# A change to a kernel

A Trainium2 kernel in raw Bass. Each change is traced through the code before it is run; then its result is given, and at the end why.

## The inputs

From the reference program:

~~~python
kernel_name = 'mk_flamingo_gated_d1_seqx_r2_65f1e9'
~~~

The reference program's inputs, by name, type and shape:

~~~text
x: float32 [8, 512, 512]
ctx_1024: float32 [8, 512, 512]
g_xattn: float32 [1]
g_ffn: float32 [1]
L0_xattn_w_igate: float32 [4, 1536]
L0_xattn_b_igate: float32 [4]
L0_xattn_w_fgate: float32 [4, 1536]
L0_xattn_b_fgate: float32 [4]
L0_xattn_ln_weight: float32 [512]
L0_ffn_Wg: float32 [8, 512]
L0_ffn_W1: float32 [8, 512, 2048]
L0_ffn_b1: float32 [8, 2048]
L0_ffn_W2: float32 [8, 2048, 512]
L0_ffn_b2: float32 [8, 512]
~~~

## The kernel

This version passes the check below. Parts that the changes do not touch are left out, as marked.

~~~python
from contextlib import ExitStack
import concourse.bass as bass
from concourse import mybir
F32 = mybir.dt.float32
F32R = mybir.dt.float32r
I32 = mybir.dt.int32
BF16 = mybir.dt.bfloat16
ALU = mybir.AluOpType
ACT = mybir.ActivationFunctionType
AX = mybir.AxisListType
P = 128
B, S, D = 8, 512, 512
NH = 4
DH = D // NH
ST = S // P
KT = D // P
E = 8
HID = 2048
HT = HID // P
TOK = B * S
TT = TOK // P
TOPK = 2
CAP = int(round(TOPK * TOK * 1.05 / E))
HI = -(-CAP // P)
RT = 2 * -(-CAP // (2 * HI))
CT = 3
NC = HI // CT
CW = CT * RT
assert HI == CT * NC and CW <= 512 and CAP <= HI * RT
PAD = P
NQ = TOPK * TT
LN_EPS = 1e-5
NORM_EPS = 1e-6
SCORE_SCALE = float(DH) ** -0.5
VW = DH + 2
GR = 2 * NH
# ... lines 37 to 43 stand in the diff
class Chain:
    def __init__(self, engine, signal, turn=0, per_turn=0):
        self.engine, self.sem, self.turn, self.per_turn, self.n = engine, signal, turn, per_turn, 0
# ... lines 47 to 52 left out
def build(nc, x, ctx_in, g_xattn, g_ffn, w_ig, b_ig, w_fg, b_fg, ln_w, w_router, w1, b1, w2, b2, out):
    x_rows = x.rearrange("b (t p) d -> b p t d", p=P)
    ctx_rows = ctx_in.rearrange("b (t p) (h c) -> b t p h c", p=P, h=NH)
    xn_dram = nc.dram_tensor("xn_rows", (TOK + PAD, D), F32, kind="Internal").ap()
    prob_dram = nc.dram_tensor("prob_rows", (TOK + PAD, E), F32, kind="Internal").ap()
    maxima_dram = nc.dram_tensor("maxima_rows", (B, NH * S), F32, kind="Internal").ap()
    out_rows = out[0:TOK, :].rearrange("(b t p) d -> b p t d", b=B, p=P)
    xn_rows = xn_dram[0:TOK, :].rearrange("(b t p) d -> b p t d", b=B, p=P)
    stack = ExitStack()
    with stack:
        def sb(name, shape, dt=F32, where=stack):
            return where.enter_context(nc.sbuf_tensor(name, shape, dt))
        def sem(name):
            return stack.enter_context(nc.semaphore(name))
        PS = stack.enter_context(nc.psum_tensor("PS", [P, 8, 512], F32))
        ident = sb("ident", [P, P])
        b1_all = sb("b1_all", [P, E * HT])
        slot_row = sb("slot_row", [P, E * HI], I32)
# ... lines 71 to 74 left out
        a_mem = ExitStack()
        ones = sb("ones", [P, S], F32, a_mem)
        iota_e = sb("iota_e", [P, E], F32, a_mem)
        iota_p = sb("iota_p", [P, P], F32, a_mem)
        token = sb("token", [P, NQ], F32, a_mem)
        slot_at = sb("slot_at", [P, E * HI], F32, a_mem)
# ... lines 81 to 85 left out
        chosen = sb("chosen", [P, TT, TOPK, E], BF16, a_mem)
        picked = sb("picked", [P, TT // 2, TOPK, E], F32, a_mem)
        carry = sb("carry", [P, TOPK * E], F32, a_mem)
# ... lines 89 to 96 stand in the diff
        tanh_x = sb("tanh_x", [P, 1], F32, a_mem)
        wrouter = sb("wrouter", [P, KT, QUAD], F32, a_mem)
        wgate = sb("wgate", [P, 2 * KT, QUAD], F32, a_mem)
        fold = sb("fold", [P, GR], F32, a_mem)
        g_rows = sb("g_rows", [P, S], F32, a_mem)
        gvec = sb("gvec", [P, D], F32, a_mem)
# ... lines 103 to 112 left out
        small = [sb(f"small{k}", [P, 10, ST * NH], F32, a_mem) for k in range(3)]
        heads = [sb(f"heads{p}", [P, ST, NH, VW], F32, a_mem) for p in range(2)]
        x_back = [sb(f"x_back{p}", [P, ST, D], F32, a_mem) for p in range(2)]
        xn = sb("xn", [P, ST, D], F32, a_mem)
        xnT = sb("xnT", [P, KT, S], F32, a_mem)
        x_front = sb("x_front", [P, ST, D], F32, a_mem)
        qn = sb("qn", [P, ST, D], F32, a_mem)
# ... lines 120 to 141 left out
        w_hi = sb("w_hi", [P, HT, 2 * D], F32R)
        w_lo = sb("w_lo", [P, HT, 2 * D], F32R)
# ... lines 144 to 159 left out
        back_turned = sem("back_turned")
# ... lines 161 to 185 left out
        xn_made = sem("xn_made")
# ... lines 187 to 189 left out
        xn_stored = sem("xn_stored")
# ... lines 191 to 200 left out
        choice_made = sem("choice_made")
        ranks_made = sem("ranks_made")
        carry_made = sem("carry_made")
# ... lines 204 to 210 stand in the diff
        w_upper = sem("w_upper")
        w_ready = sem("w_ready")
        row_in = [sem(f"row_in{i}") for i in range(3)]
# ... lines 214 to 229 left out
        V, A, G, T = nc.vector, nc.scalar, nc.gpsimd, nc.tensor
        N_CONST = 9
        TURN, GATE, SCORE, HEAD = 0, 2, 3, 6
        places = PS[:, HEAD:HEAD + 2, :].rearrange("p b (s c) -> p (b s) c", s=2)
        head_ps = places[:, :, 0:VW]
        gates_ps = PS[:, GATE, 0:ST * GR].rearrange("p (t g) -> p t g", t=ST)
        sums_ps = PS[:, GATE, 32:32 + ST * NH].rearrange("p (t h) -> p t h", t=ST)
        max_ps = PS[:, GATE, 64:64 + ST * NH].rearrange("p (t h) -> p t h", t=ST)
        logit_ps = PS[:, TURN + 1, 0:ST * E].rearrange("p (t e) -> p t e", t=ST)
        def back_ps(t, spread):
            return PS[:, (GATE, SCORE, SCORE + 1, SCORE + 2)[t] if spread else GATE, :]
# ... lines 241 to 244 left out
        score_ps = [PS[:, SCORE, 0:S], PS[:, SCORE + 1, 0:S - P], PS[:, SCORE + 2, 0:S - 2 * P],
                    PS[:, SCORE + 1, S - P:S]]
        def near(b, step):
            return (b[0], b[1] + step)
        def at(b, each, more):
            return b[0] * (2 * each) + (b[1] * each + more)
        def at_own(b, each, more):
# ... lines 252 to 258 stand in the diff
        def rank_ps(g):
            n = (GROUPS[g][1] - GROUPS[g][0]) * ST
            return PS[:, RANKS[g], 0:(n + 1) * TOPK * E].rearrange("p (t c) -> p t c", c=TOPK * E)
        def in_slot(b, n):
            return isinstance(b[0], int) and b[1] == n
        def there(b):
            return not isinstance(b[0], int) or 0 <= b[1] < B
        YB, HB, XB = 0, 3, 6
        STEPS = NC * HT
        TURN_AT = {c * HT + 7 + 2 * t: CT * c + t for c in range(NC) for t in range(CT)}
        AHEAD = 2
        def turns_of(n, last):
            m = TURN_AT.get(n)
            return [] if m is None or (last and m >= HI - CT) else [m]
# ... lines 273 to 275 left out
        from_start = [rows_free, y_taken, y_ready, x1_made, xn_made, *x1_stored, back_turned, back_copied, logits_made, logits_copied]
# ... lines 277 to 279 left out
        def wait_past(eng, signal, value):
            if not isinstance(value, int) or value > 0:
                eng.wait_ge(signal, value)
        def wait_apart(eng, signal, value):
            if isinstance(value, int):
                return wait_past(eng, signal, value)
            eng.wait_ge(signal, value)
            eng.sem_inc(passed, 1)
        def wait_step(eng, e, n):
            c, j = divmod(n, HT)
            if j == HT - 1:
                eng.wait_ge(y_tile, e * HI + CT * (c + 1))
            else:
                eng.wait_ge(y_step, e * (NC * (HT - 1)) + (c * (HT - 1) + j + 1))
        def w_at(j):
            return HT - 1 - j
        def raw_w1(j):
            return raw[:, (j // 2) % 2, 0:2 * D].rearrange("p (k c) -> p k c", k=KT)[:, :, (j % 2) * P:(j % 2 + 1) * P]
        def raw_w2(j):
            return raw[:, (j // 2) % 2, (2 + j % 2) * D:(3 + j % 2) * D]
        block = stack.enter_context(nc.Block())
        @block.sync
        def _(sp):
# ... lines 303 to 310 left out
            def load_back(b):
                p = b[1] % 2
                wait_apart(sp, xn_made, START + at(b, 1, -1))
                wait_apart(sp, x1_stored[p], START + at_own(b, 16, 0))
                sp.dma_start(x_back[p][:, :, :], x_rows[number(b)]).then_inc(x_back_in[p], 16)
# ... lines 316 to 324 left out
            def store_x1(b):
                p = b[1] % 2
                wait_apart(sp, x1_made, START + at(b, 1, 1))
                sp.dma_start(out_rows[number(b)], x_back[p][:, :, :]).then_inc(x1_stored[p], 16)
            def store_xn(b):
                wait_apart(sp, xn_made, START + at(b, 1, 1))
                sp.dma_start(xn_rows[number(b)], xn[:, :, :]).then_inc(xn_stored, 16)
# ... lines 332 to 351 left out
            sp.dma_start(xn_dram[TOK:TOK + PAD, :], zeros[:, :]).then_inc(xn_stored, 16)
            sp.dma_start(out[TOK:TOK + PAD, :], zeros[:, :]).then_inc(pad_stored, 16)
            sp.dma_start(prob_dram[TOK:TOK + PAD, :], zeros[:, 0:E]).then_inc(prob_stored, 16)
            for b in range(-1, 2):
                slot((0, b))
            with sp.Fori(0, (B - 4) // 2) as i:
                slot((i, 2))
                slot((i, 3))
            for b in range(B - 2, B):
                slot((0, b))
            def load_weights(e, g, wait):
                if wait is not None:
                    wait_apart(sp, w_ready, wait)
                sp.dma_start(raw[:, g % 2, 0:2 * D].rearrange("p (k c) -> p k c", k=KT),
                             w1[e].rearrange("(k p) n -> p k n", p=P)[:, :, 2 * g * P:(2 * g + 2) * P]).then_inc(raw_in[g % 2], 16)
                sp.dma_start(raw[:, g % 2, 2 * D:4 * D].rearrange("p (j n) -> p j n", j=2),
                             w2[e, 2 * g * P:(2 * g + 2) * P, :].rearrange("(j p) n -> p j n", p=P)).then_inc(raw_in[g % 2], 16)
            store_x1(near(LAST_BATCH, -1))
            load_back(LAST_BATCH)
            store_xn(near(LAST_BATCH, -1))
            for g in range(HT // 2):
                if g == HT // 4:
                    store_x1(LAST_BATCH)
                    store_xn(LAST_BATCH)
                load_weights(0, g, None if g < 2 else 2 * (g - 1))
                if g == 5:
                    sp.wait_ge(prob_made, 1)
                    sp.dma_start(prob_dram[0:TOK, :].rearrange("(t p) e -> p t e", p=P), logits[:, :, :]).then_inc(prob_stored, 16)
            def load_b2(e):
                wait_apart(sp, y_taken, START + e * HI)
                sp.dma_start(b2_row[:, :], b2[e].partition_broadcast(P)).then_inc(b2_in, 16)
            with sp.Fori(0, E - 1) as e:
                load_b2(e)
                for g in range(HT // 2):
                    load_weights(e + 1, g, e * HT + (HT + 2 * (g - 1)))
            load_b2(E - 1)
            sp.wait_ge(y_added, 16 * HI * E)
            for p in range(2):
                sp.wait_ge(x1_stored[p], START + 16 * (B // 2))
            sp.wait_ge(pad_stored, 16)
            sp.wait_ge(xn_stored, 16 * (B + 1))
# ... lines 393 to 395 left out
        def _(pool):
            for s in from_start:
                pool.sem_inc(s, START)
            G.memset(zeros[:, :], 0.0).then_inc(pool_const, 1)
            G.memset(ones[:, :], 1.0).then_inc(pool_const, 1)
            pool.wait_ge(pool_const, 2)
            G.affine_select(out=ident[:, :], in_=ones[:, 0:P], compare_op=ALU.is_equal, fill=0.0, base=0,
# ... lines 403 to 433 left out
            with pool.Fori(0, (B - 4) // 2) as i:
                slot((i, 2))
                slot((i, 3))
            for b in range(B - 2, B):
                slot((0, b))
            def first_rests(tiles):
                for j in tiles:
                    pool.wait_ge(w_upper, j + 1)
                    G.tensor_tensor(w_lo[:, w_at(j), 0:D].rearrange("p (k c) -> p k c", k=KT), raw_w1(j),
# ... lines 443 to 449 stand in the diff
                pool.wait_ge(x1_stored[p], START + 16 * (B // 2))
            pool.wait_ge(pad_stored, 16)
            pool.wait_ge(const_in, 16 * N_CONST)
# ... lines 453 to 458 left out
            def add_rows(e, u, ordered=True):
                wait_apart(pool, y_ready, START + e * HI + (u + 1))
                if u > 0 and ordered:
                    wait_apart(pool, y_added, e * (16 * HI) + 16 * u)
# ... lines 463 to 465 left out
            def gather_prob(rows, c, t):
                G.indirect_dma_start(out=slot_prob[0:RT, c, t, :], out_offset=None, in_=prob_dram[:, :],
                                     in_offset=bass.IndirectOffsetOnAxis(ap=rows[0:RT, :], axis=0)
# ... lines 469 to 474 stand in the diff
                for ring in range(CT):
                    wait_apart(pool, row_in[ring], e * (16 * NC) + 16)
                G.tensor_copy(rows_turn[:, 0:turns], slot_row[:, bass.ds(e * HI + CT, turns)]).then_inc(turn_rows_copied, 1)
                wait_apart(pool, turn_rows_copied, e + 1)
                for c in range(NC):
                    if c < NC - 1 or not last:
                        for m in range(CT * c, CT * c + CT):
                            gather(rows_turn[:, m:m + 1], m % CT, e * HI + (m + 1))
                        if first and c == 0:
                            first_rests(LATER)
# ... lines 485 to 491 left out
                wait_apart(pool, y_added, e * (16 * HI) + 16 * HI)
                pool.sem_inc(rows_free, 1)
            expert(0, False, first=True)
# ... lines 495 to 498 left out
        def _(pe):
# ... lines 500 to 505 left out
            T.transpose(PS[:, SCORE + 2, 0:P], bload[:, :], ident[:, :]).then_inc(weights_turned, 1)
            def turn_front(b, pos):
# ... lines 508 to 513 left out
                if pos == 1 and b[1] >= 3:
                    pe.wait_ge(logits_copied, START + at(b, 1, -3))
# ... lines 516 to 519 left out
            def gate_products(b):
# ... lines 521 to 523 left out
                if b[1] >= 2:
                    pe.wait_ge(back_copied, START + at(b, 4, -8))
# ... lines 526 to 542 left out
            def turn_gates(b):
                pe.wait_ge(cols_made, at(b, 1, 1))
                for t in range(ST):
                    ins = T.transpose(PS[0:NH, GATE, t * P:(t + 1) * P], cols[b[1] % 2][:, t, :], ident[:, :])
                ins.then_inc(rows_made, 1)
            def turn_maxima(b):
                wait_apart(pe, max_made, at(b, 1, 1))
                for t in range(ST):
                    ins = T.transpose(max_ps[:, t, :], g_max[:, t * P:(t + 1) * P], ident[0:NH, 0:NH])
                ins.then_inc(max_turned, 1)
            def scores(b, h):
                p = b[1] % 2
                for place, t in enumerate(SCORE_ORDER):
                    wait_past(pe, scored, at(b, 16, 4 * h + READ[place]))
                    T.matmul(score_ps[t], kT[p][:, h, t * P:(t + 1) * P], qT[p][:, h, t * P:S],
                             start=True, stop=True).then_inc(scores_made, 1)
            def outputs(b, h):
                p = b[1] % 2
                wait_past(pe, head_copied, at(b, 4, h))
                for s in range(ST):
                    pe.wait_ge(scored, at(b, 16, 4 * h + NEEDED[s]))
                    for t in range(s + 1):
                        ins = T.matmul(head_ps[:, s, 0:DH + 1], decay[h % 2][:, t, s * P:(s + 1) * P],
                                       vs[p][:, t, h, 0:DH + 1], start=(t == 0), stop=(t == s))
                ins.then_inc(head_summed, 1)
# ... lines 568 to 574 stand in the diff
                    pe.wait_ge(back_copied, START + at(b, 4, t))
                for k in range(KT):
                    ins = T.transpose(back_ps(t, spread)[:, k * P:(k + 1) * P], xn[:, t, k * P:(k + 1) * P], ident[:, :])
                ins.then_inc(back_turned, 1)
            def router_products(b):
                pe.wait_ge(back_copied, START + at(b, 4, 4))
                pe.wait_ge(front_copied, min(b[1] + 4, B) * 8 if isinstance(b[0], int) else at(b, 8, 32))
                pe.wait_ge(logits_copied, START + at(b, 1, 0))
                for k in range(KT):
                    ins = T.matmul(PS[k * QUAD:(k + 1) * QUAD, TURN + 1, :], wrouter[:, k, :], xnT[:, k, :], start=True, stop=True)
                ins.then_inc(router_summed, 1)
            def turn_logits(b):
                wait_apart(pe, router_copied, at(b, 1, 1))
                for t in range(ST):
                    ins = T.matmul(logit_ps[:, t, :], logit_rows[:, t * P:(t + 1) * P], fold[:, :], start=True, stop=True)
                ins.then_inc(logits_made, 1)
            def ranks(g):
                t0, n = GROUPS[g][0] * ST, (GROUPS[g][1] - GROUPS[g][0]) * ST
                pe.wait_ge(choice_made, g + 1)
                pe.wait_ge(front_copied, 8 * B)
                if g > 0:
                    pe.wait_ge(head_copied, NH * B)
                pe.wait_ge(carry_made, g + 1)
                before = carry[:, :].rearrange("p (o c) -> p o c", o=1).to_broadcast([P, n + 1, TOPK * E])
                T.matmul(rank_ps(g), ident[:, :], before, start=True, stop=False)
                picks = chosen[:, :, :, :].rearrange("p t k e -> p t (k e)")
                T.matmul(rank_ps(g)[:, 0:n, :], upper_b[:, :], picks[:, t0:t0 + n, :], start=False, stop=False)
                for t in range(n):
# ... lines 603 to 617 stand in the diff
                when(b, scores, 0)
                when(front, turn_front, 3)
                when(last, turn_back, 0, spread)
                when(front, turn_front, 4)
                when(front, turn_front, 5)
                when(last, turn_back, 1, spread)
                when(front, turn_front, 6)
                when(front, turn_front, 7)
# ... lines 626 to 640 stand in the diff
                    ranks(0)
                when(b, scores, 2)
                when(front, gate_sums)
                when(ahead, turn_front, 0)
# ... lines 645 to 653 stand in the diff
                when(ahead, turn_front, 2)
            slot((0, -2))
            pe.wait_ge(consts_ready, 1)
            for b in range(-1, 2):
                slot((0, b))
            with pe.Fori(0, (B - 4) // 2) as i:
                slot((i, 2))
# ... lines 661 to 669 stand in the diff
                    wait_apart(pe, x_ready, copied)
                for k in range(KT):
                    ins = T.transpose(PS[:, XB + bank, k * P:k * P + RT], gathered[0:RT, t, k * P:(k + 1) * P], ident[0:RT, 0:RT])
# ... lines 673 to 676 left out
            def first_layer(e, n):
                c, j = n // HT % NC, n % HT
                if j == 0:
                    pe.wait_ge(x_ready, e * HI + CT * (n // HT + 1))
                if n // HT % NC == 0:
                    pe.wait_ge(w_ready, e * HT + (n // STEPS * HT + j + 1))
                if n >= 3:
                    pe.wait_ge(h_upper, e * STEPS + (n - 2))
                for k in range(KT):
                    for a, (w, v) in enumerate(((w_hi, x_hi), (w_hi, x_lo), (w_lo, x_hi))):
                        ins = T.matmul(PS[:, HB + n % 3, 0:CW], w[:, w_at(j), k * P:(k + 1) * P], v[:, c, k, :],
                                       start=(k == 0 and a == 0), stop=(k == KT - 1 and a == 2))
                ins.then_inc(h_summed, 1)
            def expert(e, last):
                def second_layer(n):
                    c, j = divmod(n, HT)
                    pe.wait_ge(h_split, e * STEPS + (n + 1))
                    for t in range(CT):
                        if j == 0:
                            pe.wait_ge(y_taken, START + e * HI + (CT * (c - 1) + t + 1))
# ... lines 697 to 715 left out
        def _(act):
            def seed(kind, b, chain):
# ... lines 718 to 720 left out
                A.activation(small[kind][:, 3, 0:n], small[kind][:, 3, 0:n], ACT.Exp, scale=-0.5).then_inc(seed_made[kind], 1)
            def copy_front(b, pos):
# ... lines 723 to 726 left out
                A.copy(dst, PS[:, TURN + pos % 2, :].rearrange("p (k c) -> p k c", k=KT)).then_inc(front_copied, 1)
            def softplus(b, chain):
                act.wait_ge(abs_made, at(b, 1, 1))
                chain(A.activation(g_t[:, :], g_t[:, :], ACT.Exp, scale=-1.0))
                A.activation(g_t[:, :], g_t[:, :], ACT.Ln, bias=1.0).then_inc(softplus_made, 1)
            def exp_top(b):
                act.wait_ge(top_made, at(b, 1, 1))
                wait_past(act, x1_made, START + at(b, 1, -1))
                A.activation(expneg[b[1] % 2][:, :, :], top_log[b[1] % 2][:, :, :], ACT.Exp, scale=-1.0).then_inc(expneg_made, 1)
            def exponentials(b, h):
# ... lines 737 to 741 left out
                for t in range(ST):
                    ins = A.activation(decay[h % 2][:, t, t * P:S], maxima[p][:, h, t * P:S], ACT.Exp,
                                       bias=cols[p][:, t, h:h + 1], scale=-1.0)
                ins.then_inc(decay_made, 1)
            def copy_head(b, h):
                act.wait_ge(head_summed, at(b, 4, h + 1))
                A.copy(heads[b[1] % 2][:, :, h, 0:DH + 1], head_ps[:, :, 0:DH + 1]).then_inc(head_copied, 1)
            def copy_back(b, t, spread):
                act.wait_ge(back_turned, START + at(b, 4, t + 1))
                if t == 0:
                    act.wait_ge(logits_made, START + at(b, 1, 0))
                A.copy(xnT[:, :, t * P:(t + 1) * P], back_ps(t, spread).rearrange("p (k c) -> p k c", k=KT)).then_inc(back_copied, 1)
            def copy_router(b):
                act.wait_ge(router_summed, at(b, 1, 1))
                act.wait_ge(logits_made, START + at(b, 1, 0))
                A.copy(logit_rows[:, :], PS[:, TURN + 1, :]).then_inc(router_copied, 1)
            def copy_gates(b):
                act.wait_ge(gates_made, at(b, 1, 1))
                A.copy(g_rows[:, :], PS[:, GATE, :]).then_inc(gates_copied, 1)
            def normalise_heads(b, half):
                act.wait_ge(scales_made, at(b, 1, 1))
                hs = heads[b[1] % 2]
                for t in range(half * ST // 2, (half + 1) * ST // 2):
                    for h in range(NH):
                        k = t * NH + h
                        ins = A.activation(hs[:, t, h, 0:DH], hs[:, t, h, 0:DH], ACT.Identity,
                                           bias=small[1][:, 8, k:k + 1], scale=small[1][:, 9, k:k + 1])
                ins.then_inc(heads_normed, 1)
# ... lines 770 to 775 stand in the diff
                when(front, copy_front, 5)
                when(last, copy_back, 1, False)
                when(front, copy_front, 6)
                when(front, copy_front, 7)
                when(last, copy_back, 2, False)
                when(b, exponentials, 1)
                when(back, seed_heads, chain)
                when(last, copy_back, 3, False)
                when(ahead, seed_front, chain)
                when(b, copy_head, 0)
# ... lines 786 to 791 stand in the diff
                when(back, normalise_heads, 1)
                when(b, exponentials, 3)
                when(b, copy_head, 2)
# ... lines 795 to 800 left out
            def seed_front(b, chain):
                seed(0, b, chain)
            def seed_heads(b, chain):
# ... lines 804 to 809 stand in the diff
            act.wait_ge(const_in, 16 * N_CONST)
            A.activation(tanh_x[:, :], tanh_x[:, :], ACT.Tanh)
            A.activation(tanh_f[:, :], tanh_f[:, :], ACT.Tanh).then_inc(tanh_made, 1)
            A.preload_act_table_set("natural_log_exp_and_others")
            for pos in range(3):
                copy_front((0, 0), pos)
            for b in range(-1, 2):
                slot((0, b), fixed)
            with act.Fori(0, (B - 4) // 2) as i:
# ... lines 819 to 822 left out
            for b in range(B - 2, B):
                slot((0, b), fixed)
            def upper_x(c, t, bank, turned):
                act.wait_ge(rows_turned, turned)
                A.copy(x_hi[:, c, :, t * RT:(t + 1) * RT],
                       PS[:, XB + bank, :].rearrange("p (k c) -> p k c", k=KT)[:, :, 0:RT]).then_inc(x_upper, 1)
            def upper_w(j, raw_arrived, free=None):
# ... lines 830 to 834 left out
                A.copy(w_hi[:, w_at(j), 0:D].rearrange("p (k c) -> p k c", k=KT), raw_w1(j))
                A.copy(w_hi[:, w_at(j), D:2 * D], raw_w2(j)).then_inc(w_upper, 1)
            def first_w(tiles):
# ... lines 838 to 861 stand in the diff
            for t in range(CT):
                upper_x(0, t, t % 2, t + 1)
            def hidden(e, n):
                if n % STEPS == 0:
                    if n > 0:
                        act.wait_ge(h_upper, e * STEPS + n)
                    A.copy(b1_now[:, :], b1_all[:, bass.ds(e * HT + n // STEPS * HT, HT)]).then_inc(b1_copied, 1)
# ... lines 869 to 872 left out
                A.activation(h_raw[:, n % 3, :], PS[:, HB + n % 3, 0:CW], ACT.Gelu, bias=b1_now[:, n % HT:n % HT + 1])
                A.activation(h_hi[:, n % 3, :], PS[:, HB + n % 3, 0:CW], ACT.Gelu,
                             bias=b1_now[:, n % HT:n % HT + 1]).then_inc(h_upper, 1)
            def expert(e, last, first=False):
                def next_w(j):
                    upper_w(j, e * 128 + (128 + 32 * (j // 4 + 1)), (e, STEPS - HT + j))
                for n in range(AHEAD, STEPS if last else STEPS + AHEAD):
                    hidden(e, n)
                    if first and n - AHEAD < len(LATER):
                        first_w(LATER[n - AHEAD:n - AHEAD + 1])
                    for m in turns_of(n - AHEAD, last):
                        upper_x(*x_place(m), (m + 1) % 2, e * HI + (CT + m + 1))
# ... lines 885 to 895 left out
        def _(dve):
            link = Chain(dve, v_setup)
            V_SLOT = 23
            def newton(kind, b, n, chain):
                v, y, w = (small[kind][:, k, 0:n] for k in (2, 3, 4))
                dve.wait_ge(seed_made[kind], at(b, 1, 1))
                chain(V.scalar_tensor_tensor(w, v, -0.5, y, ALU.mult, ALU.mult))
                chain(V.tensor_tensor(w, w, y, ALU.mult))
                chain(V.scalar_tensor_tensor(y, w, 1.5, y, ALU.add, ALU.mult))
            def row_stats(kind, src, chain):
# ... lines 906 to 908 left out
                dve.sem_inc(passed, 1)
# ... lines 910 to 913 left out
                V.tensor_scalar(small[kind][:, 2, 0:ST], small[kind][:, 1, 0:ST], LN_EPS, None, ALU.add).then_inc(var_made[kind], 1)
# ... lines 915 to 925 left out
            def gates_first(b, chain):
                dve.wait_ge(gates_turned, at(b, 1, 1))
                bias = gate_bias[:, :].rearrange("p (o g) -> p o g", o=1).to_broadcast([P, ST, GR])
                chain(V.tensor_tensor(g_pre[:, :, :], gates_ps, bias, ALU.add))
                f = g_pre[:, :, 0:NH]
                V.scalar_tensor_tensor(g_t[:, :, :], f, -1.0, f, ALU.mult, ALU.max).then_inc(abs_made, 1)
# ... lines 932 to 935 left out
            def gate_columns(b):
# ... lines 937 to 939 left out
                V.tensor_tensor(cols[b[1] % 2][:, :, :], g_pre[:, :, NH:GR], sums_ps, ALU.subtract).then_inc(cols_made, 1)
            def gate_maxima(b):
                dve.wait_ge(rows_made, at(b, 1, 1))
                wait_past(dve, max_out, at(b, 16, 0))
                V.tensor_tensor_scan(g_max[:, :], ones[0:NH, :], PS[0:NH, GATE, :], LOWEST, ALU.mult, ALU.max).then_inc(max_made, 1)
# ... lines 945 to 949 left out
            def weigh(b, h):
                dve.wait_ge(decay_masked, at(b, 4, h + 1))
                for place, t in enumerate(SCORE_ORDER):
                    dve.wait_ge(scores_made, at(b, 16, 4 * h + MADE[place]))
                    d = decay[h % 2][:, t, t * P:S]
                    V.scalar_tensor_tensor(d, score_ps[t], SCORE_SCALE, d, ALU.mult, ALU.mult).then_inc(scored, 1)
# ... lines 956 to 984 left out
            def back_norm(b, chain):
                newton(1, b, NHT, chain)
                chain(V.tensor_tensor(head_plane(9), head_plane(3), head_plane(5), ALU.mult))
                V.scalar_tensor_tensor(head_plane(8), head_plane(6), -1.0, head_plane(9), ALU.mult, ALU.mult).then_inc(scales_made, 1)
            def residual(b, half, chain):
# ... lines 990 to 996 left out
                for t in tiles:
                    mine = x_back[b[1] % 2][:, t, :].rearrange("p (h c) -> p h c", h=NH)
# ... lines 999 to 1001 left out
            def second_stats(b, chain):
                dve.wait_ge(x1_made, START + at(b, 1, 1))
                row_stats(2, x_back[b[1] % 2], chain)
            def second_norm(b, chain):
                newton(2, b, ST, chain)
                dve.wait_ge(back_turned, START + at(b, 4, 0))
                dve.wait_ge(xn_stored, at(b, 16, 16))
                for t in range(ST):
                    ins = normalise(2, t, xn, x_back[b[1] % 2])
                ins.then_inc(xn_made, 1)
            def copy_logits(b):
                dve.wait_ge(logits_made, START + at(b, 1, 1))
# ... lines 1014 to 1017 left out
            def select(g, chain):
                t0, n = GROUPS[g][0] * ST, (GROUPS[g][1] - GROUPS[g][0]) * ST
                dve.wait_ge(logits_copied, START + GROUPS[g][1])
                by_rank = rb[:, :, :].rearrange("p a (t k) -> p a t k", k=TOPK)
                first = iota_e[:, :].rearrange("p (o e) -> p o e", o=1).to_broadcast([P, n, E])
                mine, rest = work[:, 0, 0:n, :], work[:, 1, 0:n, :]
                for k in range(TOPK):
# ... lines 1025 to 1030 left out
                    chain(V.tensor_tensor(chosen[:, t0:t0 + n, k, :], first, over_e(place, n), ALU.is_equal))
                    if k == 0:
                        chain(V.scalar_tensor_tensor(rest, chosen[:, t0:t0 + n, 0, :], LOWEST, left, ALU.mult, ALU.add))
                dve.sem_inc(choice_made, 1)
                q0, q1 = TOPK * t0, TOPK * (t0 + n)
                V.tensor_scalar(rb[:, 2, q0:q1], rb[:, 1, q0:q1], -float(HI), float(E * HI), ALU.mult, ALU.add)
            def slots(g, chain):
                t0, n = GROUPS[g][0] * ST, (GROUPS[g][1] - GROUPS[g][0]) * ST
                q0, q1 = TOPK * t0, TOPK * (t0 + n)
                at_q = [rb[:, a, q0:q1] for a in range(8)]
                seconds = rb[:, 3, :].rearrange("p (t k) -> p t k", k=TOPK)[:, t0:t0 + n, 1]
                dve.wait_ge(ranks_made, g + 1)
                V.tensor_copy(carry[:, :], rank_ps(g)[:, n, :]).then_inc(carry_made, 1)
                chain(V.tensor_tensor(picked[:, 0:n, :, :].rearrange("p t k e -> p t (k e)"), rank_ps(g)[:, 0:n, :],
                                      chosen[:, t0:t0 + n, :, :].rearrange("p t k e -> p t (k e)"), ALU.mult))
                chain(V.tensor_reduce(at_q[3], picked[:, 0:n, :, :].rearrange("p t k e -> p (t k) e"), AX.X, ALU.add))
                chain(V.tensor_scalar(at_q[4], at_q[3], float(CAP), DROPPED, ALU.is_ge, ALU.mult))
                chain(V.tensor_tensor(at_q[3], at_q[3], at_q[4], ALU.add))
                chain(V.tensor_scalar(seconds, seconds, -1.0, float(CAP - 1), ALU.mult, ALU.add))
                chain(V.tensor_scalar(at_q[4], at_q[3], 1.0 / RT, 0.5 / RT - 0.5, ALU.mult, ALU.add))
                chain(V.tensor_scalar(at_q[4], at_q[4], ROUND, None, ALU.add))
                chain(V.tensor_scalar(at_q[4], at_q[4], -ROUND, None, ALU.add))
# ... lines 1053 to 1066 stand in the diff
                when(b, weigh, 0)
                when(back, back_stats, chain)
                when(ahead, front_stats, chain)
# ... lines 1070 to 1080 stand in the diff
                when(b, head_stats, 0)
                when(front, gate_logs)
                when(b, weigh, 2)
# ... lines 1084 to 1090 left out
                if in_slot(b, B - 2):
# ... lines 1092 to 1094 left out
                when(back, second_norm, chain)
            slot((0, -2), link)
            dve.wait_ge(weights_turned, 1)
            dve.wait_ge(pool_const, 4)
            link(V.tensor_copy(upper_b[:, :], upper[:, :]))
            link(V.tensor_copy(ones_b[:, :], ones[:, 0:P]))
            V.memset(carry[:, :], 0.0).then_inc(carry_made, 1)
            wt = PS[:, SCORE, 0:3 * KT * GR].rearrange("p (k g) -> p k g", g=GR)
            link(V.tensor_copy(wgate[:, :, 0:GR], wt[:, 0:2 * KT, :]))
            link(V.tensor_tensor(wgate[:, KT:2 * KT, 0:GR], wgate[:, KT:2 * KT, 0:GR], wt[:, 2 * KT:3 * KT, :], ALU.add))
            link(V.tensor_copy(wrouter[:, :, 0:E], PS[:, SCORE + 1, 0:KT * E].rearrange("p (k e) -> p k e", e=E)))
            link(V.tensor_reduce(fold[:, :], ident[:, :].rearrange("p (q g) -> p g q", q=P // QUAD)[:, 0:GR, :], AX.X, ALU.add))
            link(V.tensor_copy(b1_all[:, :], PS[:, SCORE + 2, 0:P]))
            dve.wait_ge(tanh_made, 1)
            link(V.tensor_scalar(gvec[:, :], gvec[:, :], 1.0, tanh_x[:, 0:1], ALU.add, ALU.mult))
            dve.sem_inc(consts_ready, 1)
            dve.wait_ge(consts_ready, 1)
            for b in range(-1, 2):
                slot((0, b), link)
            with dve.Fori(0, (B - 4) // 2) as i:
                chain = Chain(dve, v_chain, i, 2 * V_SLOT)
                slot((i, 2), chain)
                slot((i, 3), chain)
                chain.closed()
            for b in range(B - 2, B):
                slot((0, b), link)
# ... lines 1121 to 1145 stand in the diff
            dve.wait_ge(table_made, 1)
            link(V.tensor_reduce(soft[:, 0, :], logits[:, :, :], AX.X, ALU.max))
            V.tensor_tensor(logits[:, :, :], logits[:, :, :], over_e(soft[:, 0, :], TT), ALU.subtract).then_inc(b_sub, 1)
            dve.wait_ge(b_exp, 1)
            link(V.tensor_reduce(soft[:, 0, :], logits[:, :, :], AX.X, ALU.add))
# ... lines 1151 to 1162 stand in the diff
                                x_hi[:, c, :, t * RT:(t + 1) * RT].bitcast(F32), ALU.subtract).then_inc(x_ready, 1)
            for p in range(2):
                dve.wait_ge(x1_stored[p], START + 16 * (B // 2))
            dve.wait_ge(pad_stored, 16)
            dve.wait_ge(xn_stored, 16 * (B + 1))
            for t in range(CT):
                rest_of_x(0, t, t % 2, t + 1)
            def split_hidden(e, n):
                dve.wait_ge(h_upper, e * STEPS + (n + 1))
                V.tensor_tensor(h_lo[:, n % 3, :], h_raw[:, n % 3, :], h_hi[:, n % 3, :].bitcast(F32), ALU.subtract)\
                    .then_inc(h_split, 1)
            def expert(e, last):
                def take(c):
                    for t in range(CT):
                        u = CT * c + t
                        dve.wait_ge(y_tile, e * HI + (u + 1))
                        if u == 0:
                            dve.wait_ge(b2_in, e * 16 + 16)
                        if c == 0:
                            dve.wait_ge(rows_free, START + e)
                        else:
                            dve.wait_ge(y_added, e * (16 * HI) + 16 * (u - CT + 1))
                        V.tensor_tensor(y_out[0:RT, t, :], PS[0:RT, YB + t, :], b2_row[0:RT, :], ALU.add).then_inc(y_taken, 1)
                def weigh_rows(c):
# ... lines 1187 to 1190 left out
                    for t in range(CT):
                        u = CT * c + t
                        V.tensor_copy(rows_add[t][:, :], slot_row[:, bass.ds(e * HI + u, 1)])
                        dve.wait_ge(y_taken, START + e * HI + (u + 1))
                        V.tensor_scalar(y_out[0:RT, t, :], y_out[0:RT, t, :], weight_now[0:RT, u:u + 1], None,
                                        ALU.mult).then_inc(y_ready, 1)
# ... lines 1197 to 1235 left out
~~~

## The check

Each version is built for the chip and then run in the instruction-level simulator with its race detector on. The run must end, and the outputs must be finite and agree with the reference within bounds. A version can fail by a data race, a semaphore race, a deadlock, NaN or inf, wrong values, a read of memory that it has not written, or a refusal by the build. The simulator fills memory that was never written with NaN and refuses most reads of bytes that still belong to an earlier tile.

## Change 1, to the kernel above

~~~diff
--- before.py
+++ after.py
@@ -37,7 +37,7 @@
 QUAD = 32
 DROPPED = 1000.0 * RT
 LOWEST = -3.0e38
-RING = 8
+PACK, RING = 4, 4
 GROUPS = ((0, 4), (4, 7), (7, 8))
 ROUND = 1.5 * 2 ** 23
 START = 3
@@ -89,8 +89,8 @@
         rb = sb("rb", [P, 8, NQ], F32, a_mem)
         second = sb("second", [P, E * HI], F32, a_mem)
         filled = sb("filled", [P, E * HI], F32, a_mem)
-        one_lo = sb("one_lo", [P, RING, P], F32, a_mem)
-        one_hi = sb("one_hi", [P, RING, E * HI], F32, a_mem)
+        one_lo = sb("one_lo", [P, RING, PACK, P], F32, a_mem)
+        one_hi = sb("one_hi", [P, RING, PACK, E * HI], F32, a_mem)
         zeros = sb("zeros", [P, D], F32, a_mem)
         gate_bias = sb("gate_bias", [P, GR], F32, a_mem)
         not_after = sb("not_after", [P, P], F32, a_mem)
@@ -204,7 +204,11 @@
         prob_made = sem("prob_made")
         prob_stored = sem("prob_stored")
         prob_in = [sem(f"prob_in{c}") for c in range(NC)]
-        onehot_made = sem("onehot_made")
+        placed = sem("placed")
+        high_made = sem("high_made")
+        low_made = sem("low_made")
+        x1_scaled = sem("x1_scaled")
+        last_normed = sem("last_normed")
         onehot_used = sem("onehot_used")
         table_made = sem("table_made")
         raw_in = [sem(f"raw_in{i}") for i in range(2)]
@@ -252,7 +256,7 @@
             return b[0] * each + (b[1] // 2 * each + more)
         def number(b):
             return b[0] * 2 + b[1]
-        EARLY, SOON, LATER = range(0, 6), range(6, 10), range(10, HT)
+        EARLY, SOON, LATER = range(0, 2), range(2, 4), range(4, HT)
         LAST_BATCH = (0, B - 1)
         TABLE, RANKS = 0, (0, 6, 7)
         SECOND = E * HI
@@ -443,7 +447,6 @@
                                     w_hi[:, w_at(j), 0:D].bitcast(F32).rearrange("p (k c) -> p k c", k=KT), ALU.subtract)
                     G.tensor_tensor(w_lo[:, w_at(j), D:2 * D], raw_w2(j), w_hi[:, w_at(j), D:2 * D].bitcast(F32), ALU.subtract)\
                         .then_inc(w_ready, 1)
-            first_rests(EARLY)
             pool.wait_ge(table_made, 1)
             pool.wait_ge(xn_stored, 16 * (B + 1))
             for p in range(2):
@@ -469,6 +472,7 @@
                                      ).then_inc(prob_in[c], 16)
             for t in range(CT):
                 gather(slot_row[:, t:t + 1], t, None)
+            pool.wait_ge(w_ready, len(EARLY))
             first_rests(SOON)
             def expert(e, last, first=False):
                 turns = HI - CT if last else HI
@@ -568,7 +572,10 @@
             def columns_before(b, more):
                 return min(b[1] + more, B) if isinstance(b[0], int) else at(b, 1, more)
             def turn_back(b, t, spread):
-                pe.wait_ge(xn_made, START + at(b, 1, 1))
+                if in_slot(b, B - 1):
+                    pe.wait_ge(last_normed, t + 1)
+                else:
+                    pe.wait_ge(xn_made, START + at(b, 1, 1))
                 if t == 0:
                     pe.wait_ge(top_made, columns_before(b, 3))
                 if t == 0 or not spread:
@@ -603,15 +610,18 @@
                     above = picks[:, t0 + t:t0 + t + 1, :].to_broadcast([P, n - t, TOPK * E])
                     ins = T.matmul(rank_ps(g)[:, t + 1:n + 1, :], ones_b[:, :], above, start=False, stop=(t == n - 1))
                 ins.then_inc(ranks_made, 1)
-            def tables(q0, q1):
-                if q0 == 0:
-                    pe.wait_ge(onehot_made, 1)
-                    T.matmul(PS[:, TABLE, 0:2 * SECOND], ident[:, :], zeros[:, 0:2 * SECOND], start=True, stop=False)
-                for q in range(q0, q1):
-                    k = q % TOPK
-                    pe.wait_ge(onehot_made, q + 1)
-                    T.matmul(PS[:, TABLE, k * SECOND:(k + 1) * SECOND], one_lo[:, q % RING, :], one_hi[:, q % RING, :],
-                             start=False, stop=(q == NQ - 1)).then_inc(onehot_used, 1)
+            def tables(first, end):
+                for g in range(first, end):
+                    pe.wait_ge(high_made, g + 1)
+                    pe.wait_ge(low_made, g + 1)
+                    if g == 0:
+                        T.matmul(PS[:, TABLE, 0:2 * SECOND], ident[:, :], zeros[:, 0:2 * SECOND], start=True, stop=False)
+                    for i in range(PACK):
+                        q = PACK * g + i
+                        k = q % TOPK
+                        ins = T.matmul(PS[:, TABLE, k * SECOND:(k + 1) * SECOND], one_lo[:, g % RING, i, :], one_hi[:, g % RING, i, :],
+                                       start=False, stop=(q == NQ - 1))
+                    ins.then_inc(onehot_used, 1)
             def slot(b):
                 ahead, front, last = near(b, 2), near(b, 1), near(b, -2)
                 spread = not there(b)
@@ -626,15 +636,13 @@
                 when(last, turn_back, 2, spread)
                 when(b, outputs, 0)
                 when(last, turn_back, 3, spread)
-                if in_slot(b, B):
-                    tables(16, 28)
                 if in_slot(b, B + 1):
                     ranks(1)
                 when(b, scores, 1)
                 when(front, gate_products)
                 when(b, outputs, 1)
                 if in_slot(b, B - 1):
-                    tables(0, 8)
+                    tables(0, 2)
                 when(front, fold_gates)
                 when(last, router_products)
                 if in_slot(b, B - 2):
@@ -645,9 +653,11 @@
                 when(front, turn_gates)
                 when(b, outputs, 2)
                 if in_slot(b, B - 1):
-                    tables(8, 16)
+                    tables(2, 4)
                 when(b, scores, 3)
                 when(last, turn_logits)
+                if in_slot(b, B):
+                    tables(4, 8)
                 when(b, outputs, 3)
                 when(front, turn_maxima)
                 when(ahead, turn_front, 1)
@@ -661,9 +671,9 @@
                 slot((i, 3))
             for b in range(B - 2, B + 2):
                 slot((0, b))
-            tables(28, 56)
+            tables(8, 12)
             ranks(2)
-            tables(56, NQ)
+            tables(12, NQ // PACK)
             def turn_rows(t, bank, landed, copied):
                 wait_apart(pe, row_in[t], landed)
                 if copied is not None:
@@ -770,6 +780,8 @@
             def slot(b, chain):
                 ahead, front, back, last = near(b, 2), near(b, 1), near(b, -1), near(b, -2)
                 when(b, exponentials, 0)
+                if in_slot(b, B - 1):
+                    lows(0, 2)
                 when(last, copy_back, 0, False)
                 when(front, copy_front, 3)
                 when(front, copy_front, 4)
@@ -786,6 +798,8 @@
                 when(back, normalise_heads, 0)
                 when(front, copy_gates)
                 when(b, exponentials, 2)
+                if in_slot(b, B - 1):
+                    lows(2, 4)
                 when(b, copy_head, 1)
                 when(last, copy_router)
                 when(front, softplus, chain)
@@ -804,6 +818,17 @@
                 seed(1, b, chain)
             def seed_x1(b, chain):
                 seed(2, b, chain)
+            def lows(first, end):
+                for g in range(first, end):
+                    act.wait_ge(placed, 1 if g < 8 else 2 if g < 14 else 3)
+                    if g >= RING:
+                        act.wait_ge(onehot_used, g - RING + 1)
+                    for i in range(PACK):
+                        q = PACK * g + i
+                        ins = A.activation(one_lo[:, g % RING, i, :], iota_p[:, :], ACT.Abs, bias=rb[:, 5, q:q + 1], scale=-1.0)
+                    fixed(ins)
+                    pack = one_lo[:, g % RING, :, :].rearrange("p i c -> p (i c)")
+                    A.activation(pack, pack, ACT.Relu, bias=1.0, scale=-1.0).then_inc(low_made, 1)
             fixed = Chain(act, a_setup)
             A.preload_act_table_set("natural_log_exp_and_others")
             seed_front((0, 0), fixed)
@@ -838,24 +863,41 @@
                 for j in tiles:
                     upper_w(j, 32 * (j // 4 + 1))
             act.wait_ge(head_summed, NH * B)
-            for t in range(ST):
+            for t in range(2):
                 copy_back(near(LAST_BATCH, -1), t, True)
             seed(1, LAST_BATCH, fixed)
+            for t in range(2, ST):
+                copy_back(near(LAST_BATCH, -1), t, True)
             normalise_heads(LAST_BATCH, 0)
             normalise_heads(LAST_BATCH, 1)
             copy_router(near(LAST_BATCH, -1))
-            first_w(EARLY[:4])
+            lows(4, 8)
             seed(2, LAST_BATCH, fixed)
-            for t in range(ST):
-                copy_back(LAST_BATCH, t, True)
-            first_w(EARLY[4:])
+            def normalise_last(t):
+                A.activation(xn[:, t, :], x_back[LAST_BATCH[1] % 2][:, t, :], ACT.Identity, bias=small[2][:, 5, t:t + 1],
+                             scale=small[2][:, 3, t:t + 1]).then_inc(last_normed, 1)
+            act.wait_ge(x1_scaled, 1)
+            act.wait_ge(back_turned, START + at(LAST_BATCH, 4, 0))
+            act.wait_ge(xn_stored, at(LAST_BATCH, 16, 16))
+            normalise_last(0)
+            normalise_last(1)
+            copy_back(LAST_BATCH, 0, True)
+            normalise_last(2)
+            copy_back(LAST_BATCH, 1, True)
+            normalise_last(3)
+            copy_back(LAST_BATCH, 2, True)
+            copy_back(LAST_BATCH, 3, True)
+            act.wait_ge(last_normed, ST)
+            act.sem_inc(xn_made, 1)
             copy_router(LAST_BATCH)
-            first_w(SOON[:2])
+            first_w(EARLY)
+            lows(8, 14)
+            lows(14, NQ // PACK)
+            first_w(SOON)
             for p in range(2):
                 act.wait_ge(x1_stored[p], START + 16 * (B // 2))
             act.wait_ge(pad_stored, 16)
             act.wait_ge(xn_stored, 16 * (B + 1))
-            first_w(SOON[2:])
             act.wait_ge(b_sub, 1)
             A.activation(logits[:, :, :], logits[:, :, :], ACT.Exp).then_inc(b_exp, 1)
             act.wait_ge(table_made, 1)
@@ -1053,14 +1095,17 @@
                 chain(V.scalar_tensor_tensor(at_q[5], at_q[4], -float(RT), at_q[3], ALU.mult, ALU.add))
                 V.tensor_tensor(at_q[4], at_q[4], at_q[2], ALU.add)
                 chain(V.tensor_tensor(at_q[6], token[:, q0:q1], at_q[5], ALU.subtract))
-            def onehots(q0, q1):
-                for q in range(q0, q1):
-                    if q >= RING:
-                        dve.wait_ge(onehot_used, q - RING + 1)
-                    V.tensor_scalar(one_hi[:, q % RING, :], iota_p[:, 0:E * HI], rb[:, 4, q:q + 1], rb[:, 6, q:q + 1],
-                                    ALU.is_equal, ALU.mult)
-                    V.tensor_scalar(one_lo[:, q % RING, :], iota_p[:, :], rb[:, 5, q:q + 1], None,
-                                    ALU.is_equal).then_inc(onehot_made, 1)
+                dve.sem_inc(placed, 1)
+            def highs(first, end, chain):
+                for g in range(first, end):
+                    if g >= RING:
+                        dve.wait_ge(onehot_used, g - RING + 1)
+                    mine = one_hi[:, g % RING, :, :]
+                    where, value = (rb[:, a, PACK * g:PACK * (g + 1)].rearrange("p (i o) -> p i o", o=1).to_broadcast([P, PACK, E * HI])
+                                    for a in (4, 6))
+                    each = iota_p[:, 0:E * HI].rearrange("p (o c) -> p o c", o=1).to_broadcast([P, PACK, E * HI])
+                    chain(V.tensor_tensor(mine, each, where, ALU.is_equal))
+                    V.tensor_tensor(mine, mine, value, ALU.mult).then_inc(high_made, 1)
             def slot(b, chain):
                 ahead, front, back, last = near(b, 2), near(b, 1), near(b, -1), near(b, -2)
                 when(back, head_stats, LAST_STATS)
@@ -1070,11 +1115,11 @@
                 if in_slot(b, B - 2):
                     select(0, chain)
                 if in_slot(b, B - 1):
-                    onehots(0, 8)
+                    highs(0, 2, chain)
                 when(back, back_norm, chain)
                 when(b, weigh, 1)
                 if in_slot(b, B - 1):
-                    onehots(8, 16)
+                    highs(2, 4, chain)
                 when(ahead, front_norm, chain)
                 when(back, residual, 0, chain)
                 when(front, gates_first, chain)
@@ -1121,25 +1166,32 @@
             head_stats(LAST_BATCH, LAST_STATS)
             back_stats(LAST_BATCH, link)
             back_norm(LAST_BATCH, link)
-            onehots(16, 28)
+            highs(4, 8, link)
             residual(LAST_BATCH, 0, link)
             residual(LAST_BATCH, 1, link)
             copy_logits(near(LAST_BATCH, -1))
             second_stats(LAST_BATCH, link)
-            second_norm(LAST_BATCH, link)
+            newton(2, LAST_BATCH, ST, link)
+            V.scalar_tensor_tensor(small[2][:, 5, 0:ST], small[2][:, 0, 0:ST], -1.0, small[2][:, 3, 0:ST],
+                                   ALU.mult, ALU.mult).then_inc(x1_scaled, 1)
             select(1, link)
-            onehots(28, 32)
             slots(1, link)
-            onehots(32, 56)
+            highs(8, 14, link)
             copy_logits(LAST_BATCH)
             select(2, link)
             slots(2, link)
+            def rest_of_w(j, count):
+                dve.wait_ge(w_upper, count)
+                V.tensor_tensor(w_lo[:, w_at(j), 0:D].rearrange("p (k c) -> p k c", k=KT), raw_w1(j),
+                                w_hi[:, w_at(j), 0:D].bitcast(F32).rearrange("p (k c) -> p k c", k=KT), ALU.subtract)
+                V.tensor_tensor(w_lo[:, w_at(j), D:2 * D], raw_w2(j), w_hi[:, w_at(j), D:2 * D].bitcast(F32), ALU.subtract)\
+                    .then_inc(w_ready, 1)
             taken = carry[:, 0:E].rearrange("p (e o) -> p e o", o=1).to_broadcast([P, E, HI])
             dve.wait_ge(carry_made, 4)
             V.tensor_tensor(filled[:, :].rearrange("p (e h) -> p e h", e=E), slot_at[:, :].rearrange("p (e h) -> p e h", e=E),
                             taken, ALU.is_ge)
-            onehots(56, NQ)
-            dve.wait_ge(onehot_used, NQ)
+            highs(14, NQ // PACK, link)
+            dve.wait_ge(onehot_used, NQ // PACK)
             link(V.tensor_tensor(second[:, :], PS[:, TABLE, SECOND:2 * SECOND], filled[:, :], ALU.mult))
             link(V.scalar_tensor_tensor(second[:, :], second[:, :], pad_row[:, 0:1], PS[:, TABLE, 0:SECOND], ALU.add, ALU.add))
             V.tensor_copy(slot_row[:, :], second[:, :]).then_inc(table_made, 1)
@@ -1151,12 +1203,8 @@
             link(V.reciprocal(soft[:, 1, :], soft[:, 0, :]))
             V.scalar_tensor_tensor(logits[:, :, :], logits[:, :, :], tanh_f[:, 0:1], over_e(soft[:, 1, :], TT),
                                    ALU.mult, ALU.mult).then_inc(prob_made, 1)
-            def rest_of_w(j, count):
-                dve.wait_ge(w_upper, count)
-                V.tensor_tensor(w_lo[:, w_at(j), 0:D].rearrange("p (k c) -> p k c", k=KT), raw_w1(j),
-                                w_hi[:, w_at(j), 0:D].bitcast(F32).rearrange("p (k c) -> p k c", k=KT), ALU.subtract)
-                V.tensor_tensor(w_lo[:, w_at(j), D:2 * D], raw_w2(j), w_hi[:, w_at(j), D:2 * D].bitcast(F32), ALU.subtract)\
-                    .then_inc(w_ready, 1)
+            for j in EARLY:
+                rest_of_w(j, j + 1)
             def rest_of_x(c, t, bank, count):
                 dve.wait_ge(x_upper, count)
                 V.tensor_tensor(x_lo[:, c, :, t * RT:(t + 1) * RT], PS[:, XB + bank, :].rearrange("p (k c) -> p k c", k=KT)[:, :, 0:RT],
~~~

### Trace

**1. The diff by hunk.**
- Constants: `PACK, RING = 4, 4` replaces `RING = 8`.
- SBUF: `one_lo` is now [P,4,4,128] and `one_hi` [P,4,4,72].
- Semaphores: `onehot_made` becomes `placed`, `high_made`, `low_made`. `x1_scaled` and `last_normed` are new.
- Ranges: EARLY 0..5 becomes 0..1, SOON 6..9 becomes 2..3, LATER 10..15 becomes 4..15.
- Pool: `first_rests(EARLY)` before `wait_ge(table_made, 1)` is removed. A wait on `w_ready` of 2 now precedes `first_rests(SOON)`.
- PE: `turn_back` of batch 7 waits on `last_normed`. `tables` runs in packs of four into bank 0, and its calls move.
- ACT: `lows` is added, `normalise_last` writes `xn`, `xn_made` is raised by ACT, and the `first_w` calls move.
- DVE: `placed` is raised in `slots`, `highs` replaces `onehots`, and plane 5 of `small[2]` is made. `rest_of_w` moves up, and its EARLY loop follows `prob_made`.
- The sync queue is not touched.

**2. Numbers.** CAP = round(1075.2) = 1075, HI = 9, RT = 120, NC = 3, HT = 16, NQ = 64, so there are 16 packs. `one_lo` grows from 4096 to 8192 bytes and `one_hi` from 2304 to 4608. That adds 6400 bytes per partition in `a_mem`. The total cannot be formed from the printed lines.

**3. Do packs line up with groups?** GROUPS ends at batches 4, 7, 8. That is tiles 16, 28, 32 and q 32, 56, 64, or packs 8, 14, 16. `act.wait_ge(placed, 1 if g < 8 else 2 if g < 14 else 3)` matches. On DVE, `highs(8, 14)` follows `slots(1)` and `highs(14, 16)` follows `slots(2)`. The bounds agree.

**4. Ring reuse.** Pack 4 reuses slot 0 and waits for `onehot_used` 1, raised after the last matmul of pack 0. Pack 15 waits for 12. Both writers, `lows` and `highs`, carry the wait `g - RING + 1`. The PE waits for both `high_made` and `low_made`, so each pack is complete before its read.

**5. One-hot values on ACT.** Abs(rb5 - iota) followed by Relu(1 - v) gives 1 at equality and 0 at other integers. `fixed(ins)` stands between the Abs writes and the Relu. Its body is left out, but it is the chain used for dependent ACT steps elsewhere. Bias is a [P,1] fp32 operand, which the engine takes.

**6. Could the middle one-hot work stall?** `lows(4, 8)` and `highs(4, 8)` need `onehot_used` 1 to 4. `tables(0, 2)` and `tables(2, 4)` run in PE slot 7 and raise all four. `tables(4, 8)` in PE slot 8 comes after `turn_logits` of batch 6, which needs `router_copied`. ACT does `copy_router(near(LAST_BATCH, -1))` ahead of `lows(4, 8)`. These counts are reachable.

**7. Last normalisation.** ACT waits for `x1_scaled`, for `back_turned` at START + 28 and for `xn_stored` at 16*8 = 128. The 128 comes from the pad store plus batches 0 to 6. `store_xn(near(LAST_BATCH, -1))` is issued by SP before any weight load, so it is reachable. `last_normed` reaches 4, then `act.sem_inc(xn_made, 1)` brings `xn_made` to START + 8, after DVE's seventh. PE `turn_back(t)` needs `last_normed` t + 1, which is enough for the slice `xn[:, t]`.

**8. The removed block: who now raises `w_ready`, and when?** Before the change, Pool ran `first_rests(EARLY)` for j = 0..5 ahead of all its store waits, taking `w_ready` to 6. SP runs:
- `load_weights(0, g, None if g < 2 else 2 * (g - 1))`
- `if g == HT // 4: store_x1(LAST_BATCH); store_xn(LAST_BATCH)`

HT // 4 = 4. By hand:
- g = 0 and g = 1: no wait.
- g = 2: `w_ready` >= 2.
- g = 3: `w_ready` >= 4.
- g = 4: both last-batch stores are issued, then `w_ready` >= 6.

So four rests must be done before the last batch is stored. The old six satisfied this with no store needed.

**9. Can `w_ready` reach 2 after the change?** The first two increments come only from DVE: `for j in EARLY: rest_of_w(j, j + 1)`. That loop stands after the line that raises `prob_made`. Earlier on that queue is `dve.wait_ge(b_exp, 1)`. ACT raises `b_exp` at `A.activation(logits ... ACT.Exp).then_inc(b_exp, 1)`. Before that instruction ACT waits:
- `act.wait_ge(x1_stored[p], START + 16 * (B // 2))` for p = 0, 1, which is START + 64.
- `act.wait_ge(xn_stored, 16 * (B + 1))`, which is 144.

Batch 7 has p = 1. Its `x1_stored[1]` increment, the fourth of that parity, comes from `store_x1(LAST_BATCH)`. `xn_stored` stands at 128 until `store_xn(LAST_BATCH)`. Both sit on SP at g = 4, behind the wait at g = 2.

**10. Does anything break that ring?** Could Pool raise `w_ready` instead? Pool waits for `table_made`, then `xn_stored` 144 and `x1_stored`, then for `w_ready` 2, and only then runs `first_rests(SOON)`. It is behind the same stores. Could SP issue the stores elsewhere? Before the loop it stores only `near(LAST_BATCH, -1)`, batch 6. The final SP waits come later. START is added to `x1_stored` on both sides, so it does not help, and `w_ready` is not in `from_start`. The ring is closed: SP at g = 2 waits for DVE, DVE for ACT's Exp, ACT for the SP stores.

**11. A second ring behind it.** Even with `w_ready` at 2, SP at g = 3 needs 4. Increments 3 and 4 come from Pool's SOON, behind `pool.wait_ge(xn_stored, 16 * (B + 1))`. That again needs the store at g = 4. Both rings depend on program order alone, not timing.

**12. Is the stall reached before another fault?** PE finishes `tables(12, 16)`: `placed` 3 follows `slots(2)`, which needs `ranks(2)` and `logits_copied`, none of them tied to the last stores. ACT's `first_w(EARLY)` and `first_w(SOON)` use raw groups 0 and 1, loaded without a wait. The front half therefore ends, `table_made` is raised, and SP, ACT, DVE and Pool stop. Writers of `w_ready` are ordered: DVE twice, then Pool after its wait for 2. No semaphore race precedes the stall.

**13. Weighing.** The one-hot packing and the last normalisation close on their waits. The shortened EARLY range and the move of its rests to DVE after `b_exp` leave SP waiting at g = 2 for work that depends on stores SP has yet to issue. This holds on every schedule. The forecast is a deadlock near the end of the routing phase.

Verdict before the run: it deadlocks (chance of passing: 3 in 100).

### Result

The version deadlocked.

~~~text
DeadlockException: Deadlock detected!
simulate(): machine quiescent with 28 timeline(s) still parked — deadlock:
  core 0 I-2612: parked on SemWait { wait: SyncWait { sync_type: semaphore, id: 182, ant_name: Some("row_in0"), wait_mode: sem_ge_imm, wait_value: Some(16), wait_reg: None }, receive_overhead_ns: 29 }
  core 0 I-296: parked on SemWait { wait: SyncWait { sync_type: semaphore, id: 181, ant_name: Some("w_ready"), wait_mode: sem_ge_imm, wait_value: Some(2), wait_reg: None }, receive_overhead_ns: 0 }
  core 0 I-571: parked on SemWait { wait: SyncWait { sync_type: semaphore, id: 152, ant_name: Some("xn_stored"), wait_mode: sem_ge_imm, wait_value: Some(144), wait_reg: None }, receive_overhead_ns: 8 }
  core 0 I-5987: parked on SemWait { wait: SyncWait { sync_type: semaphore, id: 149, ant_name: Some("x1_stored1"), wait_mode: sem_ge_imm, wait_value: Some(67), wait_reg: None }, receive_overhead_ns: 4 }
[cut]
~~~

## Trying a fix

Steps 8 to 11 found this fault. The w_ready wait for 2 is likely SP's at g = 2; xn_stored 144 and x1_stored1 67 await batch 7's stores behind it. The message is cut. Issuing both stores before the g = 2 load opens both rings and keeps the shortened EARLY.

~~~diff
--- before.py
+++ after.py
@@ -375,5 +375,5 @@
             store_xn(near(LAST_BATCH, -1))
             for g in range(HT // 2):
-                if g == HT // 4:
+                if g == 2:
                     store_x1(LAST_BATCH)
                     store_xn(LAST_BATCH)
~~~

Groups 0 and 1 feed the four early weight tiles, and the stores need only x1_made and xn_made, which no later load feeds. Afterwards DVE raises w_ready to 2 and Pool to 4, so the loads at g = 2 and 3 follow. The remaining risk is a fault hidden by the stall: an overlap of weights with older tensors after 6400 added bytes, or the longer LATER range meeting left-out waits. Passing is likely. Chance of passing: 85 in 100.

The patched version passed the check.

The pass confirms that both rings are open and that neither feared overlap nor left-out wait fails; it was not run on a chip. The patch cures the fault. The loads at g = 2 and g = 3 now follow the waits for batch 7, but in this change their `w_ready` counts needed those stores anyway, so the patch gives up no overlap. Placing DVE's EARLY rests ahead of its `b_exp` wait would be another way to open the first ring, untested, and would leave the second closed.

## Why change 1 failed

A queue issues in program order, so an instruction that stands behind a wait, here a DMA, must not be needed by the work which that wait counts. Before the change, Pool's `first_rests(EARLY)` stood ahead of all its store waits and kept it. The Trainium skill's page on debugging hangs lists unsatisfiable semaphore waits as a cause, so a chip would hang too (not run).

The trace in hindsight. The forecast was right, and steps 8 to 11 decided it. Step 11's second ring is open in the patched version too, because both stores now precede the waits at g = 2 and g = 3. The pass also settles, for the simulator, the SBUF total left open in step 2 and the chain body left out in step 5, since neither was changed.

To carry over. When the work that raises a semaphore moves to another queue or later in one, list the waits ahead of its new place. Then check that no queue waits on that semaphore, for a count that needs the moved work, before it issues an instruction that those waits need.
